# A change to a kernel

A Trainium2 kernel in raw Bass. Each change is traced through the code before it is run; then its result is given, and at the end why.

## The inputs

From the reference program:

~~~python
kernel_name = 'mk_xattn_ffn_d2_seqx_r8_4af31b'
~~~

The reference program's inputs, by name, type and shape:

~~~text
x: float32 [32, 128, 128]
ctx_1024: float32 [32, 120, 128]
L0_xattn_in_proj_weight: float32 [384, 128]
L0_xattn_in_proj_bias: float32 [384]
L0_xattn_out_proj_weight: float32 [128, 128]
L0_xattn_out_proj_bias: float32 [128]
L0_xattn_lambda_q1: float32 [4]
L0_xattn_lambda_k1: float32 [4]
L0_xattn_lambda_q2: float32 [4]
L0_xattn_lambda_k2: float32 [4]
L0_ffn_w_qkv: float32 [128, 384]
L0_ffn_w_o: float32 [128, 128]
L0_ffn_g1: float32 [128]
L0_ffn_b1: float32 [128]
L0_ffn_wg: float32 [128, 8]
L0_ffn_w1: float32 [8, 128, 512]
L0_ffn_bb1: float32 [8, 512]
L0_ffn_w2: float32 [8, 512, 128]
L0_ffn_bb2: float32 [8, 128]
L0_ffn_g2: float32 [128]
L0_ffn_b2: float32 [128]
L1_xattn_Wq: float32 [128, 128]
L1_xattn_bq: float32 [128]
L1_xattn_Wk: float32 [128, 128]
L1_xattn_bk: float32 [128]
L1_xattn_Wv: float32 [128, 128]
L1_xattn_bv: float32 [128]
L1_xattn_Wo: float32 [128, 128]
L1_xattn_bo: float32 [128]
L1_ffn_router_w: float32 [4, 128, 4]
L1_ffn_router_b: float32 [4, 4]
L1_ffn_ln_g: float32 [4, 4, 128]
L1_ffn_ln_b: float32 [4, 4, 128]
L1_ffn_w1: float32 [4, 4, 128, 512]
L1_ffn_b1: float32 [4, 4, 512]
L1_ffn_w2: float32 [4, 4, 512, 128]
L1_ffn_b2: float32 [4, 4, 128]
~~~

## The kernel

This version passes the check below. Parts that the changes do not touch are left out, as marked.

~~~python
from contextlib import ExitStack
import concourse.bass as bass
from concourse import mybir
F32 = mybir.dt.float32
BF16 = mybir.dt.bfloat16
F32R = mybir.dt.float32r
I32 = mybir.dt.int32
ALU = mybir.AluOpType
ACT = mybir.ActivationFunctionType
AX = mybir.AxisListType
P = 128
HEADS = 16
HD = P // HEADS
QUAD = 32
BANK = 512
EPS = 1e-5
LAMBDA_INIT = 0.2
CB = 4
CT = CB * P
NEG = -1.0e30
def after(eng, sem, value):
    if not isinstance(value, int) or value > 0:
        eng.wait_ge(sem, value)
# ... lines 24 to 27 left out
        self.eng, self.sem, self.base, self.n = eng, sem, 0, 0
    def slot(self, base):
        self.base, self.n = base, 0
    def link(self, ins):
        self.n += 1
        ins.then_inc(self.sem, 1)
        self.eng.wait_ge(self.sem, self.base + self.n)
# ... lines 35 to 46 left out
def attention(nc, env, tag, NB, S, NS, causal, diff, norm, d):
# ... lines 48 to 52 left out
    X, H, ident, identb = env.X, env.H, env.ident, env.identb
    VW = QUAD
    QW, KW = nb * P, nb * S
    with ExitStack() as ctx:
        def sb(name, shape, dt=F32):
            return ctx.enter_context(nc.sbuf_tensor(f"{tag}_{name}", shape, dt))
        def ps(name, shape):
            return ctx.enter_context(nc.psum_tensor(f"{tag}_{name}", shape, F32))
        sems = []
        def sem(name):
            sems.append(ctx.enter_context(nc.semaphore(f"{tag}_{name}")))
            return sems[-1]
# ... lines 65 to 68 left out
        NW = nb * (3 if merge else 2 if norm else 1)
        stats = sb("stats", [P, NW, 6])
        mv = sb("mv", [P, 2, NW, 2])
        veps = sb("veps", [P, NW])
        rstd = sb("rstd", [P, 2, NW])
# ... lines 74 to 81 left out
        E = sb("E", [P, 4, 4 * P])
# ... lines 83 to 103 left out
        if route:
            R8 = route["rank"].shape[1]
            hT = sb("hT", [P, QW])
            rw = sb("rw", [P, R8])
# ... lines 108 to 113 left out
            lg = sb("lg", by_expert)
# ... lines 115 to 197 left out
        if route:
# ... lines 199 to 203 left out
            lg_ready = sem("lg_ready")
# ... lines 205 to 240 left out
        def _(sp):
# ... lines 242 to 283 left out
            if route:
                sp.dma_start(rw[:, :], route["rw"]).then_inc(r_in, 16)
# ... lines 286 to 292 left out
            if prep:
                n_parts = 2 * prep["w1"].shape[0]
                sp.dma_start(prep["to"][:, :, 4 * BANK:], prep["bias"]).then_inc(bias_out, 16)
# ... lines 296 to 313 left out
        def _(pool):
# ... lines 315 to 323 left out
            def scatter(n):
                pool.wait_ge(pos_ready, group(n, False) + 1)
                for k in range(nb):
                    for c in range(2):
                        b = nb * n + k
                        nc.gpsimd.indirect_dma_start(route["to"], bass.IndirectOffsetOnAxis(ap=env.pos[:, b, c:c + 1], axis=0),
                                                     H[:, b, :], None).then_inc(env.scattered, 16)
# ... lines 331 to 353 left out
            def add_bias(n):
                pool.wait_ge(xn_ready, n + 1)
                nc.gpsimd.tensor_tensor(X[:, nb * n:nb * n + nb, :], X[:, nb * n:nb * n + nb, :],
                                        bo[:, :].unsqueeze(1).to_broadcast([P, nb, P]), ALU.add).then_inc(bo_added, 1)
# ... lines 358 to 361 left out
            def keys(n, k):
# ... lines 363 to 366 left out
                nc.gpsimd.tensor_tensor(Kbd[:, n % 2, k, :, :], QK[:, n % 3, o:o + S].unsqueeze(1).to_broadcast([P, 4, S]),
                                        mask[:, j:j + 4].unsqueeze(2).to_broadcast([P, 4, S]),
                                        ALU.mult).then_inc(kbd_ready, 1)
            def queries(n, k):
# ... lines 371 to 374 left out
                nc.gpsimd.tensor_tensor(Qbd[:, n % 2, k, :, :], QK[:, n % 3, o:o + P].unsqueeze(1).to_broadcast([P, 4, P]),
                                        mask[:, j:j + 4].unsqueeze(2).to_broadcast([P, 4, P]),
                                        ALU.mult).then_inc(qbd_ready, 1)
# ... lines 378 to 421 left out
        def _(act):
            def source(n):
# ... lines 424 to 426 left out
                nc.scalar.activation(srcT[:, n % 2, :], psS[:, 0:w], ACT.Copy).then_inc(srcT_ready, 1)
            def projections(n):
                act.wait_ge(qk_projected, n + 1)
                after(act, b_full, 8 * (n - 2))
                if causal:
                    nc.scalar.activation(QK[:, n % 3, :], psS[:, 0:QW + KW], ACT.Copy).then_inc(qk_ready, 1)
                    return
                nc.scalar.activation(QK[:, n % 3, QW:QW + KW], psS[:, QW:QW + KW], ACT.Identity, bias=qkb[:, 1:2])
                nc.scalar.activation(QK[:, n % 3, 0:QW], psS[:, 0:QW], ACT.Identity,
                                     bias=qkb[:, 0:1]).then_inc(qk_ready, 1)
            def value_rows(n):
                act.wait_ge(v_projected, n + 1)
                after(act, pv_done, 4 * (n - 2))
                nc.scalar.activation(Va[0:S, n % 3, :, 0:HD], psS[0:S, 0:QW].rearrange("s (h e) -> s h e", e=HD),
                                     ACT.Copy).then_inc(v_ready, 1)
            def maxima(n, k):
# ... lines 443 to 445 left out
                nc.scalar.activation(nMT[:, k, :], bank[:, 0:P], ACT.Copy).then_inc(nmT_ready, 1)
# ... lines 447 to 451 left out
            def values_out(n, k):
                act.wait_ge(pv_done, 4 * n + 2 * k + 2)
                after(act, back_done, 2 * (n - 1) + k + 1)
                nc.scalar.activation(OTs[:, k, :], psO[:, k, :], ACT.Copy).then_inc(ot_ready, 1)
# ... lines 456 to 479 left out
            def route_turned(n):
                act.wait_ge(h_transposed, n + 1)
                after(act, logits_full, n)
                nc.scalar.activation(hT[:, :], psT[:, 0:QW], ACT.Copy).then_inc(hT_ready, 1)
# ... lines 484 to 524 left out
        def _(dve):
# ... lines 526 to 536 left out
            def head_stats(n):
                p = n - 4
                if diff and n in (0, 4):
                    dve.wait_ge(x_rest if n else x_first, 16)
                if merge:
                    dve.wait_ge(x_merged, n + 1)
                statistics(p, HEADN, [X[:, nb * n + k, :] for k in range(nb)], not (merge and has(p + 6)))
            def shifts(p):
                r = p - FIRST
                dve.wait_ge(rstd_ready, r + 1)
                nc.vector.scalar_tensor_tensor(shift[:, r % 2, :], mv[:, r % 2, :, 0], -1.0, rstd[:, r % 2, :],
                                               ALU.mult, ALU.mult).then_inc(shift_ready, 1)
# ... lines 549 to 564 left out
            def tail_att(n, k):
# ... lines 566 to 572 left out
                if not diff:
                    nc.vector.tensor_tensor(att[:, k, :].rearrange("t (n e) -> t n e", e=HD), O[:, :, 0:HD], by,
                                            ALU.mult).then_inc(att_ready, 1)
                    return
                nc.vector.tensor_tensor(pv[:, k, :, :], O[:, :, 0:HD], by, ALU.mult).then_inc(att_step, 1)
# ... lines 578 to 580 left out
                nc.vector.scalar_tensor_tensor(to, two[:, :, 1, :].rearrange("t q (j m) -> t q j m", j=2), nlam[:, 0:1],
                                               two[:, :, 0, :].rearrange("t q (j m) -> t q j m", j=2),
                                               ALU.mult, ALU.add).then_inc(att_ready, 1)
# ... lines 584 to 610 left out
            def route_read(n):
# ... lines 612 to 616 left out
                nc.vector.tensor_copy(lg[:, u:u + nb, :], psT[:, o:o + nb * R8].rearrange("t (j e) -> t j e", e=R8)
                                      ).then_inc(lg_ready, 1)
            def route_pick(q):
# ... lines 620 to 622 left out
                dve.wait_ge(lg_ready, GROUPS[q][-1] + 1)
# ... lines 624 to 646 left out
            def route_place(q):
                link, tt = chain.link, nc.vector.tensor_tensor
                w = nb * len(GROUPS[q])
                m, first = slice(0, w), nb * GROUPS[q][0]
                mine_all = slice(first, first + w)
                for c, mine in ((0, k1), (1, k2)):
                    link(tt(t1[:, m, :], mine[:, m, :], rk[:, m, :], ALU.mult))
# ... lines 654 to 658 left out
                tt(env.wab[:, 1, mine_all], env.wab[:, 0, mine_all], ew[:, m], ALU.mult).then_inc(pos_ready, 1)
            def merge_sum(n):
# ... lines 661 to 663 left out
                for k in range(nb):
                    b = nb * n + k
                    mm = nc.vector.scalar_tensor_tensor(zm[:, n % 2, k, :], ya[:, n % 2, k, 0, :], env.wab[:, 0, b:b + 1], H[:, b, :],
                                                        ALU.mult, ALU.add)
                link(mm)
                for k in range(nb):
                    b = nb * n + k
                    mm = nc.vector.scalar_tensor_tensor(zm[:, n % 2, k, :], ya[:, n % 2, k, 1, :], env.wab[:, 1, b:b + 1],
                                                        zm[:, n % 2, k, :], ALU.mult, ALU.add)
# ... lines 673 to 677 left out
            chain.link(nc.vector.memset(mv[:, :, :, :], 1.0))
            dve.wait_ge(w_in, 16 * n_w)
            chain.link(nc.vector.tensor_scalar(wT[:, 0, :], wT[:, 0, :], SCALE, None, ALU.mult))
            if not causal:
                chain.link(nc.vector.tensor_scalar(qkb[:, 0:1], qkb[:, 0:1], SCALE, None, ALU.mult))
            chain.link(nc.vector.memset(Va[:, :, :, :], 0.0))
            if diff:
                for n in range(2):
                    chain.link(nc.vector.tensor_tensor(lp[:, n, :], lq[:, 2 * n, :], lq[:, 2 * n + 1, :], ALU.mult))
# ... lines 687 to 690 left out
                chain.link(nc.vector.tensor_scalar(bv[:, :], bv[:, :], 1.0 - LAMBDA_INIT, None, ALU.mult))
                chain.link(nc.vector.scalar_tensor_tensor(bv[:, :], bv[:, :], nlam[:, 0:1], bv[:, :],
                                                          ALU.mult, ALU.add))
            nc.vector.memset(Va[:, :, :, HD:HD + 1], 1.0).then_inc(setup_done, 1)
            for p in range(FIRST, LAST):
# ... lines 696 to 708 left out
                if has(p + 4):
                    head_stats(p + 4)
# ... lines 711 to 731 left out
        def _(pe):
            def source(n):
# ... lines 734 to 736 left out
                for k in range(nb):
                    mm = nc.tensor.transpose(psS[:, P * k:P * k + P],
                                             H[:, nb * n + k, :] if causal else xn[:, n % 2, k, :], ident[:, :])
                if not causal:
                    pe.wait_ge(ctx_in[n % 3], 16 * (n // 3 + 1))
                    for k in range(nb):
                        mm = nc.tensor.transpose(psS[:, QW + S * k:QW + S * k + S], cx[0:S, n % 3, k, :],
                                                 ident[0:S, 0:S])
# ... lines 745 to 837 left out
            def back(n, k):
                pe.wait_ge(ot_ready, 2 * n + k + 1)
                for q in range(4):
                    mm = nc.tensor.transpose(psO[:, k, P * q:P * q + P], OTs[:, k, P * q:P * q + P], ident[:, :])
                mm.then_inc(back_done, 1)
            def turn_att(n):
# ... lines 844 to 849 left out
                for k in range(nb):
                    mm = nc.tensor.transpose(psT[:, P * k:P * k + P], att[:, k, :], ident[:, :])
                mm.then_inc(att_transposed, 1)
            def route_turn(n):
# ... lines 854 to 857 left out
                after(pe, lg_ready, min(n, N))
# ... lines 859 to 871 left out
                if has(n):
                    for k in range(nb):
                        mm = nc.tensor.transpose(psT[:, P * k:P * k + P], H[:, nb * n + k, :], ident[:, :])
                    mm.then_inc(h_transposed, 1)
            def route_logits(n):
# ... lines 877 to 880 left out
                for k in range(nb):
                    mm = nc.tensor.matmul(psT[:, o + R8 * k:o + R8 * k + R8], hT[:, P * k:P * k + P], rw[:, :],
                                          start=True, stop=True)
                mm.then_inc(logits_full, 1)
            def project_out(n):
                pe.wait_ge(attT_ready, n + 1)
                if route:
                    after(pe, lg_ready, n - 2)
# ... lines 889 to 932 left out
def mixture(nc, env, tag, E, L, d):
    X, H, ident = env.X, env.H, env.ident
    post = L == 1
    NCH = env.NB // CB
    K = L * NCH
    G = K * E
    FT = 4
    HI, LO = 0, 1
    W1, W2 = 0, 1
    GELU = ACT.Gelu_apprx_tanh if post else ACT.Gelu
    AT = (dict(xT=1, logits=2, pick=3, tanh=4, weigh=5) if post else
          dict(xT=1, logits=1, pick=2, tanh=3, weigh=3))
    with ExitStack() as ctx:
        def sb(name, shape, dt=F32):
            return ctx.enter_context(nc.sbuf_tensor(f"{tag}_{name}", shape, dt))
        def ps(name, shape):
            return ctx.enter_context(nc.psum_tensor(f"{tag}_{name}", shape, F32))
        sems = []
        def sem(name):
            sems.append(ctx.enter_context(nc.semaphore(f"{tag}_{name}")))
            return sems[-1]
        gd = nc.dram_tensor(f"{tag}_gd", (2, E, CT), F32).ap()
        WB = 1 if post else 2
        raw = sb("raw", [P, 2, 2, FT * P])
        ws = sb("ws", [P, WB, E, 2, 2, FT * P], F32R)
        b1 = sb("b1", [P, L * E * FT])
        b2 = sb("b2", [P, L * E])
        rw = sb("rw", [P, L * E])
        rank = sb("rank", [P, E])
        xT = sb("xT", [P, CT])
        xe = sb("xe", [P, 2, 2, CT], F32R)
        lg = sb("lg", [P, CB, E])
# ... lines 965 to 967 left out
        k2 = sb("k2", [P, CB, E])
        wk = sb("wk", [P, 2, CB, E])
        m1 = sb("m1", [P, CB])
        m2 = sb("m2", [P, CB])
        r1 = sb("r1", [P, CB])
        gap = sb("gap", [P, CB])
        th = sb("th", [P, CB])
# ... lines 975 to 981 stand in the diff
        yT = sb("yT", [P, 2, CT])
        st = sb("st", [P, CB, 6])
        mv = sb("mv", [P, CB, 2])
        veps = sb("veps", [P, CB])
        rstd = sb("rstd", [P, CB])
        z = sb("z", [P, CB, P])
        if post:
            gb = sb("gb", [P, 2, P])
        else:
# ... lines 991 to 996 stand in the diff
        psY = ps("psY", [P, 2, BANK])
        psH = ps("psH", [P, BANK])
        psZ = ps("psZ", [P, BANK])
        c_in = sem("c_in")
        raw_in = [sem("raw_in0"), sem("raw_in1")]
        w_high = sem("w_high")
        w_ready = sem("w_ready")
        b1_full = sem("b1_full")
        b1_ready = sem("b1_ready")
# ... lines 1006 to 1013 stand in the diff
        tanh_ready = sem("tanh_ready")
        comb_ready = sem("comb_ready")
        gd_written = sem("gd_written")
        gs_in = [sem("gs_in0"), sem("gs_in1"), sem("gs_in2")]
        xh_transposed = sem("xh_transposed")
        xhi_ready = sem("xhi_ready")
        xlo_ready = sem("xlo_ready")
        r_full = sem("r_full")
        h_ready = sem("h_ready")
        hlo_ready = sem("hlo_ready")
# ... lines 1024 to 1027 left out
        z_read = sem("z_read")
# ... lines 1029 to 1036 left out
        def layer(n):
            return n // NCH
        def mine(n):
            c = n % NCH
            return slice(CB * c, CB * c + CB)
        def head(n):
            return 0 < n < K
        def prepares(k):
            return not post and layer(k) + 1 < L and 1 <= k % NCH <= E
        def folded(k):
            return E * (layer(k) + 1) + min(k % NCH, E) if layer(k) + 1 < L else L * E
        @block.sync
        def _(sp):
            def load_expert(m):
                after(sp, w_ready, 2 * (m - 1))
                if not post:
                    after(sp, b1_ready, m - 1)
                sp.dma_start(raw[:, m % 2, W1, :], d["w1"][m]).then_inc(raw_in[m % 2], 16)
                sp.dma_start(raw[:, m % 2, W2, :].rearrange("p (t m) -> p t m", t=FT),
# ... lines 1056 to 1066 left out
            sp.dma_start(rw[:, :], d["rw"]).then_inc(c_in, 16)
# ... lines 1068 to 1072 left out
            else:
                sp.dma_start(lng[:, :], d["lng"]).then_inc(c_in, 16)
                sp.dma_start(lnb[:, :], d["lnb"]).then_inc(c_in, 16)
                sp.dma_start(rb[:, :], d["rb"].partition_broadcast(P)).then_inc(c_in, 16)
# ... lines 1077 to 1083 left out
            for k in range(K):
                l, c = k // NCH, k % NCH
                if c < E and l + 1 < L:
                    load_expert((l + 1) * E + c)
                if k + 1 < K:
# ... lines 1089 to 1091 left out
                if not post and l == L - 1 and c > 0:
# ... lines 1093 to 1095 left out
            if not post:
                sp.wait_ge(x_out, NCH)
                sp.dma_start(d["out"][CB * (NCH - 1):CB * NCH].rearrange("b t m -> t b m"),
                             X[:, CB * (NCH - 1):CB * NCH, :]).then_inc(out_written, 16)
                sp.wait_ge(out_written, 16 * NCH)
        @block.gpsimd
        def _(pool):
# ... lines 1103 to 1105 left out
            def col(t):
                return t.unsqueeze(2).to_broadcast([P, CB, E])
            def rstds(n):
                pool.wait_ge(stats_ready, n + 1)
                link(tt(veps[:, :], mv[:, :, 1], env.eps[:, 0:1].to_broadcast([P, CB]), ALU.add))
                ins = tt(rstd[:, :], veps[:, :], env.minus_half[:, 0:1].to_broadcast([P, CB]), ALU.pow)
# ... lines 1112 to 1115 left out
            def normalize(n):
                rstds(n)
                after(pool, xh_transposed, n)
                link(tt(z[:, :, :], H[:, mine(n), :], mv[:, :, 0:1].to_broadcast([P, CB, P]), ALU.subtract))
                tt(z[:, :, :], z[:, :, :], rstd[:, :].unsqueeze(2).to_broadcast([P, CB, P]),
                   ALU.mult).then_inc(xh_ready, 1)
            def route_weigh(n):
# ... lines 1123 to 1125 left out
                link(ts(wa[:, :], th[:, :], 0.5, 0.5, ALU.mult, ALU.add))
                link(ts(wb[:, :], th[:, :], -0.5, 0.5, ALU.mult, ALU.add))
                link(tt(wk[:, 0, :, :], k1[:, :, :], col(wa[:, :]), ALU.mult))
                link(tt(wk[:, 1, :, :], k2[:, :, :], col(wb[:, :]), ALU.mult))
# ... lines 1130 to 1136 left out
            def split_expert(m, which):
                l, e = m // E, m % E
                src, to = raw[:, m % 2, which, :], ws[:, l % 2, e, which, :, :]
                if which == W1:
                    pool.wait_ge(raw_in[m % 2], 32 * (m // 2 + 1))
                    after(pool, expert_done, (l - 1) * NCH * E)
                    pool.wait_ge(w_ready, 2 * m)
                    link(tt(wt[:, :], src, lng[:, m:m + 1].to_broadcast([P, FT * P]), ALU.mult))
                    src = wt[:, :]
                tt(to[:, HI, :], src, env.zero[:, 0:1].to_broadcast([P, FT * P]), ALU.add).then_inc(w_high, 1)
                pool.wait_ge(w_high, 2 * m + which + 1)
                tt(to[:, LO, :], src, to[:, HI, :], ALU.subtract).then_inc(w_ready, 1)
            def affine(k):
                pool.wait_ge(zn_ready, k + 1)
                for n, op in ((0, ALU.mult), (1, ALU.add)):
                    link(tt(z[:, :, :], z[:, :, :], gb[:, n, :].unsqueeze(1).to_broadcast([P, CB, P]), op))
                tt(X[:, mine(k), :], X[:, mine(k), :], z[:, :, :], ALU.add).then_inc(x_out, 1)
            def residual(k):
                pool.wait_ge(z_read, k + 1)
                tt(X[:, mine(k), :], X[:, mine(k), :], H[:, mine(k), :], ALU.add).then_inc(x_out, 1)
            def tail(k, step):
# ... lines 1158 to 1161 left out
                if not post and step == 2 and layer(k) == L - 1:
                    residual(k)
            if not post:
                normalize(0)
            pool.wait_ge(c_in, 16 * n_c)
            route_weigh(0)
            if not post:
                for which in (W1, W2):
                    split_expert(E - 1, which)
            for k in range(K):
                n = k + 1
                for e in range(E):
# ... lines 1174 to 1183 stand in the diff
                        tail(k - 1, e)
            for g in (G - 2, G - 1):
                add_expert(g)
            for step in range(E):
                tail(K - 1, step)
# ... lines 1189 to 1200 stand in the diff
            def head_xh(n):
                act.wait_ge(xh_transposed, n + 1)
                high_part(n, psZ)
            def head_tanh(n):
                act.wait_ge(gap_ready, n + 1)
                nc.scalar.activation(th[:, :], gap[:, :], ACT.Tanh, scale=0.5).then_inc(tanh_ready, 1)
            def gelus(g, f):
                l, e = g // (E * NCH), g % E
# ... lines 1209 to 1221 stand in the diff
            for k in range(K):
                n = k + 1
                for e in range(E):
                    g = k * E + e
                    if not post and k == 0:
                        act.wait_ge(b1_ready, e + 1)
                    elif not post and e == 0 and k % NCH == 0:
                        act.wait_ge(b1_ready, (layer(k) + 1) * E)
# ... lines 1230 to 1242 stand in the diff
        def _(dve):
            chain = Chain(dve, dve_chain)
            link = chain.link
            def col(t):
                return t.unsqueeze(2).to_broadcast([P, CB, E])
            def row(t):
                return t.unsqueeze(1).to_broadcast([P, CB, E])
            def split_weights(m):
                dve.wait_ge(raw_in[m % 2], 32 * (m // 2 + 1))
                if not post:
                    link(nc.vector.tensor_scalar(wt[:, :], raw[:, m % 2, W1, :], lng[:, m:m + 1], None, ALU.mult))
                for which, src in ((W1, raw[:, m % 2, W1, :] if post else wt[:, :]), (W2, raw[:, m % 2, W2, :])):
                    nc.vector.tensor_copy(ws[:, 0, m, which, HI, :], src).then_inc(w_high, 1)
                    dve.wait_ge(w_high, 2 * m + which + 1)
                    nc.vector.tensor_tensor(ws[:, 0, m, which, LO, :], src, ws[:, 0, m, which, HI, :],
                                            ALU.subtract).then_inc(w_ready, 1)
            def whole_bias(m, bank):
                dve.wait_ge(b1_full, m + 1)
                nc.vector.tensor_tensor(b1f[:, FT * m:FT * m + FT], b1[:, FT * m:FT * m + FT], bank[:, 0:FT],
                                        ALU.add).then_inc(b1_ready, 1)
            def head_stats(n):
                for j in range(CB):
                    mm = nc.vector.bn_stats(st[:, j, :], H[:, CB * (n % NCH) + j, :])
                link(mm)
                apart(nc, env)
                for j in range(CB):
                    mm = nc.vector.bn_aggr(mv[:, j, :], st[:, j, :])
                mm.then_inc(stats_ready, 1)
            def head_low(n):
                dve.wait_ge(xhi_ready, n + 1)
                bank = psH if post else psZ
                nc.vector.tensor_tensor(xe[:, n % 2, LO, :], bank[:, :], xe[:, n % 2, HI, :],
                                        ALU.subtract).then_inc(xlo_ready, 1)
            def head_logits(n):
                dve.wait_ge(logits_full, n + 1)
                full = psH[:, 0:CB * E].rearrange("t (j e) -> t j e", e=E)
# ... lines 1279 to 1288 stand in the diff
                for src, top, mask in ((lg, m1, k1), (l2, m2, k2)):
                    if src is l2:
                        link(nc.vector.scalar_tensor_tensor(l2[:, :, :], k1[:, :, :], 3.0 * NEG, lg[:, :, :],
                                                            ALU.mult, ALU.add))
                    link(nc.vector.tensor_reduce(top[:, :], src[:, :, :], AX.X, ALU.max))
                    link(nc.vector.tensor_tensor(t1[:, :, :], src[:, :, :], col(top[:, :]), ALU.is_ge))
                    link(nc.vector.tensor_tensor(t1[:, :, :], t1[:, :, :], row(rank[:, :]), ALU.mult))
                    link(nc.vector.tensor_reduce(r1[:, :], t1[:, :, :], AX.X, ALU.max))
                    link(nc.vector.tensor_tensor(mask[:, :, :], t1[:, :, :], col(r1[:, :]), ALU.is_equal))
# ... lines 1298 to 1304 stand in the diff
                at = layer(k) * E + e
                dve.wait_ge(gs_in[g % 3], 16 * (g // 3 + 1))
                dve.wait_ge(expert_done, g + 1)
                if e > 0:
                    after(dve, y_summed, k * (E - 1) + max(e - 2, 0))
                else:
                    after(dve, z_full, k - 1)
                to = yg[:, e % 2, :] if e else yT[:, k % 2, :]
                nc.vector.scalar_tensor_tensor(to, psY[:, g % 2, :], b2[:, at:at + 1], gs[:, g % 3, :],
                                               ALU.add, ALU.mult).then_inc(yg_ready, 1)
            def finish(k):
                dve.wait_ge(z_full, k + 1)
                zz = psZ[:, :].rearrange("t (j m) -> t j m", m=P)
                if not post:
                    nc.vector.tensor_tensor(H[:, mine(k), :], H[:, mine(k), :], zz, ALU.add).then_inc(z_read, 1)
                    return
                after(dve, x_out, k)
                nc.vector.tensor_tensor(z[:, :, :], H[:, mine(k), :], zz, ALU.add).then_inc(z_read, 1)
                dve.wait_ge(z_read, k + 1)
                for j in range(CB):
                    mm = nc.vector.bn_stats(st[:, j, :], z[:, j, :])
                link(mm)
                apart(nc, env)
                for j in range(CB):
                    mm = nc.vector.bn_aggr(mv[:, j, :], st[:, j, :])
                mm.then_inc(stats_ready, 1)
            def finish_norm(k):
                dve.wait_ge(rstd_ready, k + 1)
                for j in range(CB):
# ... lines 1334 to 1346 stand in the diff
            if not post:
                whole_bias(1, psZ)
            for k in range(K):
                n = k + 1
                for e in range(E):
                    g = k * E + e
                    if post and k == 0 and e + 2 < E:
                        split_weights(e + 2)
                    if e == 2 and k > 0:
                        finish(k - 1)
                    hidden_low(g, 0)
                    if e == 2 and head(n) and post:
                        head_low(n)
                    if e == AT["pick"] and head(n):
# ... lines 1361 to 1372 stand in the diff
                    hidden_low(g, 3)
                    if g == 0 and not post:
                        split_weights(2)
                    if not post and g in (0, 1):
                        whole_bias(g + 2, psZ)
                    if g > 0:
                        weigh_expert(g - 1)
            weigh_expert(G - 1)
            finish(K - 1)
            if post:
# ... lines 1383 to 1396 stand in the diff
                for j in range(CB):
                    mm = nc.tensor.matmul(psH[:, E * j:E * j + E], xT[:, P * j:P * j + P], rw[:, l * E:l * E + E],
                                          start=True, stop=True)
# ... lines 1400 to 1406 stand in the diff
            def bias_fold(m, bank):
                pe.wait_ge(raw_in[m % 2], 32 * (m // 2 + 1))
                after(pe, b1_ready, m)
                for f in range(FT):
                    mm = nc.tensor.matmul(bank[:, f:f + 1], raw[:, m % 2, W1, P * f:P * f + P], lnb[:, m:m + 1],
                                          start=True, stop=True)
                mm.then_inc(b1_full, 1)
            def three_passes(out, stationary, moving, start, stop):
                nc.tensor.matmul(out, stationary(HI), moving(HI), start=start, stop=False)
                nc.tensor.matmul(out, stationary(LO), moving(HI), start=False, stop=False)
                return nc.tensor.matmul(out, stationary(HI), moving(LO), start=False, stop=stop)
            def step(g):
                if g < G:
                    k, e = g // E, g % E
                    l = layer(k)
                    if k % NCH == 0:
                        pe.wait_ge(w_ready, 2 * (l * E + e + 1))
                    if e == 0:
                        pe.wait_ge(xhi_ready, k + 1)
                        pe.wait_ge(xlo_ready, k + 1)
                if g > 0:
                    i = g - 1
                    ko, eo = i // E, i % E
# ... lines 1430 to 1436 stand in the diff
                        if f == 0:
                            after(pe, yg_ready, i - 1)
                        pe.wait_ge(hlo_ready, FT * i + f + 1)
                        mm = three_passes(psY[:, i % 2, :], lambda part: ws[:, lo % 2, eo, W2, part, P * f:P * f + P],
                                          lambda part: hp[:, i % 2, part, f, :], f == 0, f == FT - 1)
                if g > 0:
# ... lines 1443 to 1465 stand in the diff
                pe.wait_ge(xlo_ready, 1)
                bias_fold(1, psZ)
            for k in range(K):
                n = k + 1
# ... lines 1470 to 1489 stand in the diff
        stage.close()
        clear(nc, sems)
def experts(nc, env, tag, E, T, d):
    ident = env.ident
    FT = 4
    HI, LO = 0, 1
    WB, XB = 4, 3
    WIDE = 4 * BANK + 2 * FT
    PER = env.NB // CB
    BLOCKS = PER * E + T - 2 * PER
    with ExitStack() as ctx:
        def sb(name, shape, dt=F32):
            return ctx.enter_context(nc.sbuf_tensor(f"{tag}_{name}", shape, dt))
        def ps(name, shape):
            return ctx.enter_context(nc.psum_tensor(f"{tag}_{name}", shape, F32))
        sems = []
        def sem(name):
            sems.append(ctx.enter_context(nc.semaphore(f"{tag}_{name}")))
            return sems[-1]
        ws = sb("ws", [P, WB, WIDE], F32R)
        xin = sb("xin", [P, XB, CB, P])
        xe = sb("xe", [P, 2, 2, CT], F32R)
        h32 = sb("h32", [P, FT, CT])
        hp = sb("hp", [P, 2, 2, FT, CT], F32R)
        yT = sb("yT", [P, 2, CT])
        yr = sb("yr", [P, 2, CT])
# ... lines 1516 to 1524 left out
        psR = ps("psR", [P, FT, BANK])
        psY = ps("psY", [P, 2, BANK])
        psX = ps("psX", [P, BANK])
        psZ = ps("psZ", [P, BANK])
# ... lines 1529 to 1532 left out
        xhi_ready = sem("xhi_ready")
        xlo_ready = sem("xlo_ready")
        r_full = sem("r_full")
        h_ready = sem("h_ready")
        hlo_ready = sem("hlo_ready")
# ... lines 1538 to 1576 left out
        def _(act):
            def high_part(t):
                act.wait_ge(x_turned, t + 1)
                after(act, r_full, FT * (t - 1))
                nc.scalar.activation(xe[:, t % 2, HI, :], psX[:, :], ACT.Copy).then_inc(xhi_ready, 1)
            def gelus(t, f):
                bias = ws[:, t % WB, 4 * BANK + f:4 * BANK + f + 1].bitcast(F32)
                act.wait_ge(r_full, FT * t + f + 1)
                after(act, hlo_ready, FT * (t - 1) + f + 1)
                nc.scalar.activation(h32[:, f, :], psR[:, f, :], ACT.Gelu_apprx_tanh, bias=bias)
                after(act, tile_done, t - 1)
                nc.scalar.activation(hp[:, t % 2, HI, f, :], psR[:, f, :], ACT.Gelu_apprx_tanh,
                                     bias=bias).then_inc(h_ready, 1)
            high_part(0)
            for t in range(T):
                for f in range(FT):
                    gelus(t, f)
                    if f == 0 and t + 1 < T:
                        high_part(t + 1)
        @block.vector
        def _(dve):
            chain = Chain(dve, dve_chain)
            link, tt = chain.link, nc.vector.tensor_tensor
            def bc(ap, shape, at):
                return ap.unsqueeze(at).to_broadcast(shape)
            def low_part(t):
                dve.wait_ge(xhi_ready, t + 1)
                tt(xe[:, t % 2, LO, :], psX[:, :], xe[:, t % 2, HI, :], ALU.subtract).then_inc(xlo_ready, 1)
            def hidden_low(t, f):
                dve.wait_ge(h_ready, FT * t + f + 1)
                tt(hp[:, t % 2, LO, f, :], h32[:, f, :], hp[:, t % 2, HI, f, :], ALU.subtract).then_inc(hlo_ready, 1)
            def outputs_biased(t):
                dve.wait_ge(tile_done, t + 1)
                after(dve, y_turned, t - 1)
                nc.vector.tensor_scalar(yT[:, t % 2, :], psY[:, t % 2, :],
                                        ws[:, t % WB, 4 * BANK + FT:4 * BANK + FT + 1].bitcast(F32), None,
                                        ALU.add).then_inc(yT_ready, 1)
            def outputs_read(t):
                dve.wait_ge(y_turned, t + 1)
                after(dve, y_out[t % 2], 16 * (t // 2))
                nc.vector.tensor_copy(yr[:, t % 2, :], psZ[:, :]).then_inc(yr_ready, 1)
# ... lines 1618 to 1624 left out
            link(tt(over[:, :, :], bc(tiles[:, :], [P, E, E], 1), incl, ALU.mult))
# ... lines 1626 to 1628 left out
            link(tt(past[:, :, :], past[:, :, :], bc(tiles[:, :], [P, T, E], 1), ALU.mult))
            link(nc.vector.tensor_reduce(gone[:, :], past[:, :, :], AX.X, ALU.add))
            link(tt(gone[:, :], tau, gone[:, :], ALU.subtract))
            link(nc.vector.scalar_tensor_tensor(block_of[:, :], whose[:, :], float(PER), gone[:, :], ALU.mult, ALU.add))
# ... lines 1633 to 1636 left out
            for t in range(T + 1):
                for f in range(FT):
# ... lines 1639 to 1648 left out
        def _(pe):
            def part(t, at):
                return lambda k, f: ws[:, t % WB, at + BANK * k + P * f:at + BANK * k + P * f + P]
            def three_passes(out, stationary, moving, start, stop):
                nc.tensor.matmul(out, stationary(HI), moving(HI), start=start, stop=False)
                nc.tensor.matmul(out, stationary(LO), moving(HI), start=False, stop=False)
                return nc.tensor.matmul(out, stationary(HI), moving(LO), start=False, stop=stop)
            def rows_turned(t):
                pe.wait_ge(x_in[t % XB], 16 * (t // XB + 1))
                after(pe, xlo_ready, t)
                for j in range(CB):
                    mm = nc.tensor.transpose(psX[:, P * j:P * j + P], xin[:, t % XB, j, :], ident[:, :])
                mm.then_inc(x_turned, 1)
            def back(t):
                pe.wait_ge(yT_ready, t + 1)
                after(pe, yr_ready, t)
                for j in range(CB):
                    mm = nc.tensor.transpose(psZ[:, P * j:P * j + P], yT[:, t % 2, P * j:P * j + P], ident[:, :])
                mm.then_inc(y_turned, 1)
            def step(t):
                if t < T:
                    pe.wait_ge(w_in[t % WB], 16 * (t // WB + 1))
                    pe.wait_ge(xhi_ready, t + 1)
                    pe.wait_ge(xlo_ready, t + 1)
                for f in range(FT):
                    if t < T:
                        after(pe, h_ready, FT * (t - 1) + f + 1)
                        w1 = part(t, 0)
                        three_passes(psR[:, f, :], lambda k: w1(k, f), lambda k: xe[:, t % 2, k, :], True,
                                     True).then_inc(r_full, 1)
                    if t > 0:
# ... lines 1680 to 1683 left out
                        pe.wait_ge(hlo_ready, FT * i + f + 1)
                        mm = three_passes(psY[:, i % 2, :], lambda k: w2(k, f), lambda k: hp[:, i % 2, k, f, :], f == 0,
                                          f == FT - 1)
# ... lines 1687 to 1698 left out
def build(nc, a, NB, S):
    with ExitStack() as ctx:
        env = Env()
        env.NB = NB
        env.X = ctx.enter_context(nc.sbuf_tensor("X", [P, NB, P], F32))
        env.H = ctx.enter_context(nc.sbuf_tensor("H", [P, NB, P], F32))
        env.ident = ctx.enter_context(nc.sbuf_tensor("ident", [P, P], F32))
        env.identb = ctx.enter_context(nc.sbuf_tensor("identb", [P, P], BF16))
# ... lines 1707 to 1718 left out
        rows = nc.dram_tensor("rows", (blocks, P, CT), F32).ap()
        parts8 = nc.dram_tensor("parts8", (E8, P, 4 * BANK + 8), F32).ap()
        const_in = ctx.enter_context(nc.semaphore("const_in"))
        with nc.Block() as block:
            @block.sync
            def _(sp):
                sp.dma_start(env.ident[:, :], a["c_ident"]).then_inc(const_in, 16)
# ... lines 1726 to 1732 left out
        attention(nc, env, "xa0", NB, S, 2 * HEADS, False, True, False, dict(
            wide, x=a["x"], ctx=a["ctx"], w=a["xa0_w"], qkb=a["xa0_qkb"], bv=a["xa0_bv"], bo=a["xa0_bo"],
            lam=[a[f"lam{n}"] for n in range(4)], prep=dict(w1=a["m0_w1"], w2=a["m0_w2"], bias=a["m0_bias"], to=parts8,
                                                            rows=rows)))
        attention(nc, env, "sa", NB, P, HEADS, True, False, True, dict(
            narrow, sel=a["c_selw"], w=a["sa_w"], cm=a["c_cm"], part_of=a["c_part_of"], gb=a["sa_gb"],
            route=dict(rw=a["m0_rw"], rank=a["c_rank8"], tri=a["c_tri"], base=a["c_base8"], b2=a["m0_b2"], lay=a["c_lay8"],
# ... lines 1740 to 1744 left out
        mixture(nc, env, "m1", a["c_rank4"].shape[1], a["m1_b2"].shape[1] // a["c_rank4"].shape[1], dict(
            {n: a[f"m1_{n}"] for n in ("w1", "w2", "b1", "b2", "rw", "lng", "lnb", "rb")},
            rank=a["c_rank4"], out=a["out"]))
def constants(NP, NB, S):
    bf = mybir.dt.np(BF16)
    r = NP.arange
    c = {"ident": NP.eye(P, dtype="float32"), "identb": NP.eye(P).astype(bf),
         "eps": NP.full((P, 1), EPS, "float32"), "minus_half": NP.full((P, 1), -0.5, "float32"),
# ... lines 1753 to 1764 left out
    c["tri"] = NP.stack([r(P)[None, :] > r(P)[:, None], NP.ones((P, P))], 1).astype(bf)
    first = r(8) * NB * P
    c["base8"] = NP.broadcast_to(first[None], (P, 8)).astype("float32")
    lay = [first, r(8) * CT, (r(8)[None, :] <= r(8)[:, None]).ravel(), r(2 * NB // CB + 7)]
# ... lines 1769 to 1772 left out
def kernel(**inputs):
# ... lines 1774 to 1778 left out
    NB, T, D = i["x"].shape
    S = i["ctx_1024"].shape[1]
    L, E4, _, F = i["L1_ffn_w1"].shape
# ... lines 1782 to 1784 left out
    arr = {
# ... lines 1786 to 1800 left out
        "m1_w1": i["L1_ffn_w1"].reshape(L * E4, D, F), "m1_w2": i["L1_ffn_w2"].reshape(L * E4, F, D),
        "m1_b2": i["L1_ffn_b2"].reshape(L * E4, D).T, "m1_b1": i["L1_ffn_b1"].reshape(L * E4 * F // P, P).T,
        "m1_rw": i["L1_ffn_router_w"].transpose(1, 0, 2).reshape(D, L * E4),
        "m1_lng": i["L1_ffn_ln_g"].reshape(L * E4, D).T, "m1_lnb": i["L1_ffn_ln_b"].reshape(L * E4, D).T,
        "m1_rb": i["L1_ffn_router_b"].reshape(L * E4),
# ... lines 1806 to 1815 left out
~~~

## The check

Each version is built for the chip and then run in the instruction-level simulator with its race detector on. The run must end, and the outputs must be finite and agree with the reference within bounds. A version can fail by a data race, a semaphore race, a deadlock, NaN or inf, wrong values, a read of memory that it has not written, or a refusal by the build. The simulator fills memory that was never written with NaN and refuses most reads of bytes that still belong to an earlier tile.

## Change 1, to the kernel above

~~~diff
--- before.py
+++ after.py
@@ -975,7 +975,6 @@
         wa = sb("wa", [P, CB])
         wb = sb("wb", [P, CB])
         comb = sb("comb", [P, E, CB])
-        h32 = sb("h32", [P, FT, CT])
         hp = sb("hp", [P, 2, 2, FT, CT], F32R)
         gs = sb("gs", [P, 3, CT])
         yg = sb("yg", [P, 2, CT])
@@ -991,6 +990,10 @@
             lng = sb("lng", [P, L * E])
             lnb = sb("lnb", [P, L * E])
             rb = sb("rb", [P, L * E])
+            ones = sb("ones", [P, P])
+            cs = sb("cs", [P, L * E])
+            sigma = sb("sigma", [P, CB])
+            lm = sb("lm", [P, CB, E])
             wt = sb("wt", [P, FT * P])
             b1f = sb("b1f", [P, L * E * FT])
         psR = ps("psR", [P, FT, BANK])
@@ -1006,8 +1009,10 @@
         stats_ready = sem("stats_ready")
         rstd_ready = sem("rstd_ready")
         xh_ready = sem("xh_ready")
-        x_transposed = sem("x_transposed")
         xT_ready = sem("xT_ready")
+        ones_ready = sem("ones_ready")
+        cs_full = sem("cs_full")
+        cs_ready = sem("cs_ready")
         logits_full = sem("logits_full")
         lg_ready = sem("lg_ready")
         gap_ready = sem("gap_ready")
@@ -1174,10 +1179,12 @@
                     g = k * E + e
                     if g > 1 and (g - 2) % E > 0:
                         add_expert(g - 2)
-                    if e == 0 and not post and head(n):
-                        normalize(n)
+                    if g == 0 and head(1):
+                        normalize(1)
                     if e == AT["weigh"] and head(n):
                         route_weigh(n)
+                    if e == 3 and head(n + 1):
+                        normalize(n + 1)
                     if prepares(k) and e >= 2:
                         split_expert(folded(k) - 1, W1 if e == 2 else W2)
                     if k > 0:
@@ -1189,12 +1196,9 @@
         @block.scalar
         def _(act):
             def head_x(n):
-                act.wait_ge(x_transposed, n + 1)
+                act.wait_ge(xh_transposed, n + 1)
                 after(act, logits_full, n)
-                nc.scalar.activation(xT[:, :], psH[:, :], ACT.Copy).then_inc(xT_ready, 1)
-                if post:
-                    act.wait_ge(x_transposed, n + 1)
-                    high_part(n, psH)
+                nc.scalar.activation(xT[:, :], psZ[:, :], ACT.Copy).then_inc(xT_ready, 1)
             def high_part(n, bank):
                 after(act, r_full, FT * E * (n - 1))
                 nc.scalar.activation(xe[:, n % 2, HI, :], bank[:, :], ACT.Copy).then_inc(xhi_ready, 1)
@@ -1209,13 +1213,11 @@
                 at = (l * E + e) * FT + f
                 bias = b1[:, at:at + 1] if post else b1f[:, at:at + 1]
                 act.wait_ge(r_full, FT * g + f + 1)
-                after(act, hlo_ready, FT * (g - 1) + f + 1)
-                nc.scalar.activation(h32[:, f, :], psR[:, f, :], GELU, bias=bias)
                 after(act, expert_done, g - 1)
-                nc.scalar.activation(hp[:, g % 2, HI, f, :], psR[:, f, :], GELU, bias=bias).then_inc(h_ready, 1)
+                nc.scalar.activation(hp[:, g % 2, HI, f, :], psR[:, f, :], GELU, bias=bias)
+                nc.scalar.activation(psR[:, f, :], psR[:, f, :], GELU, bias=bias).then_inc(h_ready, 1)
             head_x(0)
-            if not post:
-                head_xh(0)
+            head_xh(0)
             act.wait_ge(c_in, 16 * n_c)
             if post:
                 head_tanh(0)
@@ -1230,13 +1232,13 @@
                     gelus(g, 0)
                     if g == 0 and not post:
                         head_tanh(0)
-                    if e == 3 and head(n) and not post:
-                        head_xh(n)
+                    if e == 1 and head(n):
+                        head_x(n)
                     if e == AT["tanh"] and head(n):
                         head_tanh(n)
                     gelus(g, 1)
-                    if e == AT["xT"] and head(n):
-                        head_x(n)
+                    if e == 1 and head(n):
+                        head_xh(n)
                     gelus(g, 2)
                     gelus(g, 3)
         @block.vector
@@ -1279,10 +1281,14 @@
                 if post:
                     nc.vector.tensor_copy(lg[:, :, :], full).then_inc(lg_ready, 1)
                 else:
-                    l = layer(n)
-                    nc.vector.tensor_tensor(lg[:, :, :], full,
-                                            rb[:, l * E:l * E + E].unsqueeze(1).to_broadcast([P, CB, E]),
-                                            ALU.add).then_inc(lg_ready, 1)
+                    mine_l = slice(E * layer(n), E * layer(n) + E)
+                    dve.wait_ge(xh_ready, n + 1)
+                    link(nc.vector.tensor_tensor(sigma[:, :], veps[:, :], rstd[:, :], ALU.mult))
+                    link(nc.vector.tensor_tensor(lm[:, :, :], mv[:, :, 0:1].to_broadcast([P, CB, E]), row(cs[:, mine_l]),
+                                                 ALU.mult))
+                    link(nc.vector.tensor_tensor(lm[:, :, :], lm[:, :, :], row(rb[:, mine_l]), ALU.add))
+                    link(nc.vector.tensor_tensor(lg[:, :, :], full, col(sigma[:, :]), ALU.mult))
+                    nc.vector.tensor_tensor(lg[:, :, :], lg[:, :, :], lm[:, :, :], ALU.add).then_inc(lg_ready, 1)
             def route_pick(n):
                 dve.wait_ge(lg_ready, n + 1)
                 after(dve, comb_ready, n)
@@ -1298,7 +1304,7 @@
                 nc.vector.tensor_tensor(gap[:, :], m1[:, :], m2[:, :], ALU.subtract).then_inc(gap_ready, 1)
             def hidden_low(g, f):
                 dve.wait_ge(h_ready, FT * g + f + 1)
-                nc.vector.tensor_tensor(hp[:, g % 2, LO, f, :], h32[:, f, :], hp[:, g % 2, HI, f, :],
+                nc.vector.tensor_tensor(hp[:, g % 2, LO, f, :], psR[:, f, :], hp[:, g % 2, HI, f, :],
                                         ALU.subtract).then_inc(hlo_ready, 1)
             def weigh_expert(g):
                 k, e = g // E, g % E
@@ -1334,13 +1340,15 @@
                     mm = nc.vector.tensor_scalar(z[:, j, :], z[:, j, :], mv[:, j, 0:1], rstd[:, j:j + 1],
                                                  ALU.subtract, ALU.mult)
                 mm.then_inc(zn_ready, 1)
-            if not post:
-                head_stats(0)
+            head_stats(0)
+            nc.vector.memset(ones[:, :], 1.0).then_inc(ones_ready, 1)
             dve.wait_ge(c_in, 16 * n_c)
             split_weights(0)
             if not post:
                 whole_bias(0, psH)
             head_low(0)
+            dve.wait_ge(cs_full, 1)
+            nc.vector.tensor_copy(cs[:, :], psH[:, 0:L * E]).then_inc(cs_ready, 1)
             head_logits(0)
             route_pick(0)
             split_weights(1)
@@ -1361,12 +1369,14 @@
                         head_logits(n)
                         route_pick(n)
                     hidden_low(g, 1)
-                    if e == 3 and head(n) and not post:
-                        head_low(n)
-                    if e == 0 and head(n) and not post:
-                        head_stats(n)
+                    if g == 0 and head(1):
+                        head_stats(1)
+                    if e == 3 and head(n + 1):
+                        head_stats(n + 1)
                     if e == 3 and post and k > 0:
                         finish_norm(k - 1)
+                    if e == 1 and head(n):
+                        head_low(n)
                     hidden_low(g, 2)
                     if e == 0 and k > 0 and prepares(k - 1):
                         whole_bias(folded(k - 1) - 1, psZ)
@@ -1383,14 +1393,14 @@
                 finish_norm(K - 1)
         @block.tensor
         def _(pe):
-            def head_x(n):
-                after(pe, lg_ready, n)
-                for j in range(CB):
-                    mm = nc.tensor.transpose(psH[:, P * j:P * j + P], H[:, CB * (n % NCH) + j, :], ident[:, :])
-                mm.then_inc(x_transposed, 1)
+            def sums():
+                pe.wait_ge(ones_ready, 1)
+                nc.tensor.matmul(psH[:, 0:L * E], ones[:, :], rw[:, :], start=True, stop=True).then_inc(cs_full, 1)
+                pe.wait_ge(cs_ready, 1)
             def head_logits(n):
                 l = layer(n)
                 pe.wait_ge(xT_ready, n + 1)
+                after(pe, lg_ready, n)
                 if post:
                     pe.wait_ge(xhi_ready, n + 1)
                     pe.wait_ge(xlo_ready, n + 1)
@@ -1400,7 +1410,9 @@
                 mm.then_inc(logits_full, 1)
             def head_xh(n):
                 pe.wait_ge(xh_ready, n + 1)
-                after(pe, z_read, n - 1)
+                after(pe, z_read, n - 2)
+                if n > 1:
+                    pe.wait_ge(b1_ready, folded(n - 2))
                 for j in range(CB):
                     mm = nc.tensor.transpose(psZ[:, P * j:P * j + P], z[:, j, :], ident[:, :])
                 mm.then_inc(xh_transposed, 1)
@@ -1430,7 +1442,7 @@
                     lo = layer(ko)
                 for f in range(FT):
                     if g < G:
-                        after(pe, h_ready, FT * (g - 1) + f + 1)
+                        after(pe, hlo_ready, FT * (g - 1) + f + 1)
                         three_passes(psR[:, f, :], lambda part: ws[:, l % 2, e, W1, part, P * f:P * f + P],
                                      lambda part: xe[:, k % 2, part, :], True, True).then_inc(r_full, 1)
                     if g > 0:
@@ -1443,23 +1455,22 @@
                     mm.then_inc(expert_done, 1)
             def back(k):
                 pe.wait_ge(y_summed, (k + 1) * (E - 1))
-                if not post:
-                    n = min(k + 1, K - 1)
-                    pe.wait_ge(xhi_ready, n + 1)
-                    pe.wait_ge(xlo_ready, n + 1)
-                    pe.wait_ge(b1_ready, folded(k))
+                n = min(k + 2, K - 1)
+                pe.wait_ge(xT_ready, n + 1)
+                pe.wait_ge(xhi_ready, n + 1)
+                pe.wait_ge(xlo_ready, n + 1)
+                pe.wait_ge(b1_ready, folded(k))
                 after(pe, z_read, k)
                 for j in range(CB):
                     mm = nc.tensor.transpose(psZ[:, P * j:P * j + P], yT[:, k % 2, P * j:P * j + P], ident[:, :])
                 mm.then_inc(z_full, 1)
-            head_x(0)
-            if not post:
-                head_xh(0)
+            head_xh(0)
             pe.wait_ge(c_in, 16 * n_c)
             if not post:
                 pe.wait_ge(xT_ready, 1)
                 bias_fold(0, psH)
                 pe.wait_ge(b1_ready, 1)
+            sums()
             head_logits(0)
             pe.wait_ge(lg_ready, 1)
             if not post:
@@ -1470,20 +1481,21 @@
                 for e in range(E):
                     g = k * E + e
                     step(g)
-                    if not post and g in (0, 1):
+                    if g in (0, 1):
+                        pe.wait_ge(xT_ready, g + 1)
+                        pe.wait_ge(xhi_ready, g + 1)
+                        pe.wait_ge(xlo_ready, g + 1)
                         bias_fold(g + 2, psZ)
-                    if e == 2 and head(n) and not post:
-                        pe.wait_ge(b1_ready, E)
+                    if e == 0 and head(n):
+                        if k == 0:
+                            pe.wait_ge(b1_ready, 3)
                         head_xh(n)
-                    if e == 0 and head(n):
-                        head_x(n)
                     if e == AT["logits"] and head(n):
                         head_logits(n)
                     if e == 1 and k > 0:
                         back(k - 1)
                     if e == 3 and prepares(k):
-                        pe.wait_ge(xlo_ready, n + 1)
-                        pe.wait_ge(xhi_ready, n + 1)
+                        after(pe, z_read, k)
                         bias_fold(folded(k) - 1, psZ)
             step(G)
             back(K - 1)
~~~

### Trace

1. The hunks, in order.
 - SBUF: `h32` goes; `ones`, `cs`, `sigma`, `lm` come, in the `else` of `if post`.
 - Semaphores: `x_transposed` goes; `ones_ready`, `cs_full`, `cs_ready` come.
 - Pool: `normalize(1)` at g=0, then `normalize(n + 1)` at e=3.
 - ACT: `xT` is copied from psZ; the second gelu writes psR in place; both head copies move to e=1.
 - DVE: logits are rebuilt from `sigma`, `mv`, `cs`, `rb`; `hidden_low` reads psR; `head_stats` goes to e=3 and `head_low` to e=1.
 - PE: the raw-H transpose goes; `sums` comes; `head_xh` moves to e=0; `step` waits on `hlo_ready`; `back` and `bias_fold` get other waits.

2. Space and legality. `h32` frees 4·512·4 = 8192 bytes per partition and the new tensors are under 1 KiB, so no sum is needed. `ones` exists only when `post` is false, and the shown call is the multi-layer one. Each DVE operation has at most one PSUM operand (such as `full` or `psR[:, f, :]`). ACT writes psR as F32, a 4-byte dtype; the Trainium skill's PSUM page allows that.

3. Algebra. psZ now holds (x−mean)·rstd transposed. Raw x·rw = sigma·(z·rw) + mean·colsum(rw), and sigma = `veps*rstd` = veps^0.5. `sums` multiplies all-ones by `rw`, so every partition of `cs` holds the column sums for all L·E columns. `mine_l` picks the layer. `rb` is added. Values agree up to fp32 rounding.

4. `cs` and `ones`: who writes first? DVE memsets `ones` and increments `ones_ready`; PE waits for it and has already waited `c_in` for `rw`. psH held `bias_fold(0)`, read by DVE before `b1_ready` 1, which PE waits for before `sums()`. DVE waits `cs_full`, copies, increments `cs_ready`; PE waits for that before the logits, and DVE then waits `logits_full`. Both RAW on `cs` and WAR on psH close.

5. Are `mv`, `veps`, `rstd` still chunk n's when `head_logits(n)` reads them? Chunk 1: stats at g=0, read at g=2, and `head_stats(2)` at g=3. Generally the read is at (k, e=2) and the overwrite at (k, e=3) on the same queue. `dve.wait_ge(xh_ready, n + 1)` makes Pool's writes visible and shows that its reads of `mv` are finished. Pool's `rstds(n+1)` waits `stats_ready` n+2, later than the linked DVE reads. One buffer suffices.

6. In-place gelu. ACT reads psR into `hp` HI, then overwrites psR; both are in a strict FIFO, and `h_ready` is on the second. DVE subtracts after `h_ready`, increments `hlo_ready`. PE rewrites bank f only after `hlo_ready` 4(g−1)+f+1. So in bank f PE, ACT, DVE, PE take turns. The removed ACT wait guarded `h32`, which is gone; for psR the chain through `r_full` covers it. `hp[g % 2]` is guarded by `expert_done` g−1. The first matmul of each group has `start=True`, so ACT's data is never accumulated.

7. psZ, first trips. `head_xh(0)` is followed by `xT_ready` 1, `xlo_ready` 1, then `bias_fold(1)`. At g=0 `bias_fold(2)` waits `b1_ready` 2. Then PE waits `b1_ready` 3: does DVE reach `whole_bias(2)`? It needs `hidden_low(0,0..3)`, whose W1 passes ended in `step(0)`, and expert 2's raw data. It does. `head_xh(1)` then needs `xh_ready` 2: Pool first runs `split_expert(3)`, which needs `w_ready` 6 from DVE's `split_weights(2)` at g=0, before which no PE work beyond `bias_fold(2)` is needed; the load of raw 3 waits only `w_ready` 4 and `b1_ready` 2. Some SP preamble lines are left out. No cycle shows.

8. At g=1 ACT runs gelu(1,0), `head_x(1)`, gelu(1,1), `head_xh(1)`; DVE runs `head_low(1)` after `hidden_low(1,1)`. PE after `step(1)` waits `xT_ready`, `xhi_ready`, `xlo_ready` 2, then `bias_fold(3)`. ACT's two reads precede `xhi_ready`, DVE's read follows it, so psZ has no collision. `head_logits(1)` then fills psH, guarded by `lg_ready` 1.

9. Middle trip, k=1. At g=4 `head_xh(2)` waits `z_read` 0 and `b1_ready` folded(0)=4, which covers `bias_fold(3)`. At g=5 `head_logits(2)` waits `xT_ready` 3, then `back(0)` waits `xT_ready`, `xhi_ready`, `xlo_ready` 3 and `y_summed` 3; Pool's add of expert 3 follows DVE's weigh at g=4. DVE `finish(0)` at g=6 gives `z_read` 1. At g=7 `bias_fold(4)` waits `z_read` 1. At g=8 `head_xh(3)` waits `z_read` 1 and `b1_ready` 5; DVE reaches `whole_bias(4)` after `hidden_low(8,2)`, all fed by `step(8)`. `xh_ready` 4 comes from g=7. Every handover of the bank is covered.

10. Last trip. k=K−1 has no head; `back(K-2)` and `back(K-1)` use n=K−1, so counts of K, reached at k=K−2. `folded` is L·E there, reached. `head(n + 1)` is false at k=K−2, so no extra `normalize` or `head_stats` is left waiting.

11. `z`, `xT`, `xe`, H. `normalize(n)` waits `xh_transposed` n before writing `z`. The `xT` copy waits `logits_full` n. `xe[n % 2]` waits `r_full` 16(n−1), exactly chunk n−2's uses. `head_stats(k+2)` at (k, 3) reads H of chunk k+2−NCH, finished by then if NCH is at least 3; `prepares` uses remainders 1 to E=4 to prepare all the experts, so NCH is at least 5.

12. Weighing: the riskiest new access is psZ's reuse by `back` and `bias_fold` with `head_xh` moved two steps earlier; the three waits in `back` and the same three under `if g in (0, 1):`, with PE's `z_read` and `b1_ready` waits, close it. Residual risks are unprinted SP order and a near-tie in routing flipped by rounding. The forecast is a pass.

Verdict before the run: it passes the check (chance of passing: 85 in 100).

### Result

The version passed the check. It also gave the right result on a Trainium2 chip.

## Why change 1 passed

A near version failed with a data race:

~~~text
PsumBankConflict: PSUM bank conflict (core 0): PE WRITE(m1_psZ) and the earlier Activation READ(m1_psZ) both use PSUM bank 7, partitions 0-31, and nothing orders them: the earlier instruction is Activation instruction #1443 and engine PE is only synchronized with Activation instructions through #1440.
Prior Instruction I-25194 : ACT Activation wait:S[m1_xh_transposed]>=2 out=[dt.float32r@m1_xe_set+1024:[[2048, 128], [1, 512]]] in=[dt.float32@m1_psZ_set:[[512, 128], [1, 512]], 0, 1, 0] func=ActivationFunctionType.Copy  update:S[m1_xhi_ready]++1
[cut]
~~~

From that version to this one:

~~~diff
--- before.py
+++ after.py
@@ -1217,6 +1217,6 @@
                 nc.scalar.activation(hp[:, g % 2, HI, f, :], psR[:, f, :], GELU, bias=bias)
                 nc.scalar.activation(psR[:, f, :], psR[:, f, :], GELU, bias=bias).then_inc(h_ready, 1)
+            head_x(0)
             head_xh(0)
-            head_x(0)
             act.wait_ge(c_in, 16 * n_c)
             if post:
@@ -1234,10 +1234,10 @@
                         head_tanh(0)
                     if e == 1 and head(n):
-                        head_xh(n)
+                        head_x(n)
                     if e == AT["tanh"] and head(n):
                         head_tanh(n)
                     gelus(g, 1)
-                    if e == AT["xT"] and head(n):
-                        head_x(n)
+                    if e == 1 and head(n):
+                        head_xh(n)
                     gelus(g, 2)
                     gelus(g, 3)
@@ -1370,6 +1370,4 @@
                         route_pick(n)
                     hidden_low(g, 1)
-                    if e == 1 and head(n):
-                        head_low(n)
                     if g == 0 and head(1):
                         head_stats(1)
@@ -1378,4 +1376,6 @@
                     if e == 3 and post and k > 0:
                         finish_norm(k - 1)
+                    if e == 1 and head(n):
+                        head_low(n)
                     hidden_low(g, 2)
                     if e == 0 and k > 0 and prepares(k - 1):
@@ -1482,5 +1482,8 @@
                     g = k * E + e
                     step(g)
-                    if not post and g in (0, 1):
+                    if g in (0, 1):
+                        pe.wait_ge(xT_ready, g + 1)
+                        pe.wait_ge(xhi_ready, g + 1)
+                        pe.wait_ge(xlo_ready, g + 1)
                         bias_fold(g + 2, psZ)
                     if e == 0 and head(n):
~~~

The fragile place is `psZ`: the transposed normalized chunk is read there by ACT twice (`head_x` into `xT`, `head_xh` into `xe` HI) and by DVE in `head_low`, after which PE writes `bias_fold(g + 2, psZ)` into the same bank. The line that keeps it right is the group under `if g in (0, 1):`, where PE waits `xT_ready`, `xhi_ready` and `xlo_ready` for `g + 1` before the fold.

The near version has only `if not post and g in (0, 1):` there. Its message names a PE write of `m1_psZ` against the ACT Copy that waits `xh_transposed` >= 2 and increments `xhi_ready`: that is `head_xh(1)`. PE was synchronized with ACT only through #1440, the read is #1443. The message does not print the PE instruction, but the writer is `bias_fold(3, psZ)` at g=1: it is the first PE write of `psZ` after `head_xh(1)`, and the waits before it reach only ACT work of g=0.

Here `pe.wait_ge(xhi_ready, g + 1)` orders that pair directly; the `xT_ready` and `xlo_ready` waits order the other two reads. The rule, that two engines must not touch one bank and quadrant unordered, is in the message and on the Trainium skill's PSUM page.

The trace in hindsight. The forecast was right. Step 8 decided it: at g=1 the three waits precede `bias_fold(3)`, the place where the near version fails. Steps 7 and 9 cover the other users of `psZ`.

Step 11's bound, "so NCH is at least 5", holds. `prepares` has `1 <= k % NCH <= E` and `folded(k)` uses `min(k % NCH, E)`, so the splits and folds of all four experts are issued by `k % NCH` = 4; remainder 4 needs NCH > 4, so the number stands, resting on `E` = 4, taken from the rank4 name. Step 1 has one slip: "both head copies move to e=1" is true only of `head_xh`. `head_x` already stood at e=1, since `AT["xT"]` is 1, and moves from after `gelus(g, 1)` to before it. No later step rests on this.

Step 7's raw-load order rested on left-out lines. The result settles its deadlock doubt for this build and run, and the routing near-tie for the tested inputs.

To carry over. When a PSUM bank gains a second reader or its next writer moves, list every reader on each engine and check that the writer waits, directly or through a chain of waits, on a semaphore incremented by each reader or by a later compute instruction of its engine.
